# A change to a kernel

A Trainium2 kernel in raw Bass. Each change is traced through the code before it is run; then its result is given, and at the end why.

## The inputs

The reference program's inputs, by name, type and shape:

~~~text
L0_attn_x: float32 [8, 512, 256]
L0_attn_w_qkv: float32 [256, 768]
L0_attn_b_qkv: float32 [768]
L0_attn_w_out: float32 [256, 256]
L0_attn_b_out: float32 [256]
L0_ffn_wqkv: float32 [2, 256, 1536]
L0_ffn_q_scale: float32 [2, 64]
L0_ffn_k_scale: float32 [2, 64]
L0_ffn_wo: float32 [2, 512, 256]
L0_ffn_ln_g: float32 [2, 256]
L0_ffn_ln_b: float32 [2, 256]
L0_ffn_w1: float32 [2, 256, 1364]
L0_ffn_b1: float32 [2, 1364]
L0_ffn_w2: float32 [2, 682, 256]
L0_ffn_b2: float32 [2, 256]
~~~

## The kernel

This version passes the check below. Parts that the changes do not touch are left out, as marked.

~~~python
from contextlib import ExitStack
from dataclasses import dataclass
import numpy as np
import concourse.bass as bass
from concourse import mybir
F32 = mybir.dt.float32
F32R = mybir.dt.float32r
BF16 = mybir.dt.bfloat16
ALU = mybir.AluOpType
ACT = mybir.ActivationFunctionType
AX = mybir.AxisListType
P = 128
NEG = -1.0e30
MADE = 15
LN_EPS = 1e-5
NB, S, DM = 8, 512, 256
TB = S // P
KT = DM // P
AH, AD = 16, 16
HP = 4
AG = AH // HP
FH, FD = 8, 64
INNER = FH * FD
HID = 682
DEPTH = 2
def wait_apart(eng, K, sem, value):
    if not isinstance(value, int):
        value = eng.snap(eng.to_reg(value))
        eng.wait_ge(K["made"], MADE)
    eng.wait_ge(sem, value)
def constants(nc, ctx):
    sb = lambda name, shape, dt: ctx.enter_context(nc.sbuf_tensor(name, shape, dt))
    return {
# ... lines 34 to 39 left out
        "made": ctx.enter_context(nc.semaphore("const_made")),
    }
def make_constants(pool, k):
    made = k["made"]
    pool.memset(k["ident"][:, :], 0.0).then_inc(made, 1)
    pool.wait_ge(made, 1)
    pool.affine_select(out=k["ident"][:, :], in_=k["ident"][:, :], compare_op=ALU.not_equal, fill=1.0, base=0,
                       pattern=[[-1, P]], channel_multiplier=1).then_inc(made, 1)
    pool.memset(k["identb"][:, :], 0.0).then_inc(made, 1)
    pool.memset(k["window"][:, :, :], 0.0).then_inc(made, 1)
    pool.memset(k["window_sw"][:, :, :], 0.0).then_inc(made, 1)
    pool.wait_ge(made, 5)
    pool.affine_select(out=k["identb"][:, :], in_=k["identb"][:, :], compare_op=ALU.not_equal, fill=1.0, base=0,
                       pattern=[[-1, P]], channel_multiplier=1).then_inc(made, 1)
    for m, n, sign in ((k["window"], 1, -1), (k["window"], 0, 1)):
        pool.affine_select(out=m[:, n, :], in_=m[:, n, :], compare_op=ALU.is_ge, fill=NEG, base=0,
                           pattern=[[sign, P]], channel_multiplier=-sign).then_inc(made, 1)
    for at in (0, P // 2):
        pool.wait_ge(made, 8 + 4 * at // P)
        m = k["window_sw"][at:at + P // 2]
        pool.affine_select(out=m[:, 0, :], in_=m[:, 0, :], compare_op=ALU.is_ge, fill=NEG, base=at - P // 2,
                           pattern=[[1, P]], channel_multiplier=-1).then_inc(made, 1)
        pool.affine_select(out=m[:, 1, :], in_=m[:, 1, :], compare_op=ALU.is_ge, fill=NEG, base=P // 2 - at,
                           pattern=[[-1, P]], channel_multiplier=1).then_inc(made, 1)
    pool.wait_ge(made, 12)
    pool.memset(k["half"][:, :], -0.5).then_inc(made, 1)
    pool.memset(k["least"][:, 0:1], -1e-24).then_inc(made, 1)
    pool.memset(k["least"][:, 1:2], 1e-24).then_inc(made, 1)
    pool.wait_ge(made, MADE)
class Stage:
    def __init__(self, steps, ahead, opening, base, **engines):
        self.steps, self.ahead, self.opening, self.base, self.engines = steps, ahead, opening, base, engines
# ... lines 72 to 107 left out
PLACES = [
    dict(w=0, work=32768, xt=69632, Q=77888, K=98368, V=114752, rots=122944, xr=127040, negm=131136, mrow=135232,
         PT=140352, PS=156736, rr=162880, pick=166976, zt=172096, zh=180288, zl=188480, wo=196672),
    dict(w=131136, work=163968, xt=155712, Q=100416, K=0, V=16384, rots=200832, xr=94976, negm=40960, mrow=45056,
         PT=50688, PS=67072, rr=73216, pick=93696, zt=77312, zh=85504, zl=32768, wo=122944)]
class ZeroRows:
    def __init__(self, nc, ctx, rows):
        self.rows, self.tile = rows, ctx.enter_context(nc.sbuf_tensor("zero_row", [NB, DM // 4], F32))
        self.made, self.out = ctx.enter_context(nc.semaphore("zero_set")), ctx.enter_context(nc.semaphore("zero_out"))
    def set(self, dve):
        dve.memset(self.tile[:, :], 0.0).then_inc(self.made, 1)
    def store(self, sp):
        sp.wait_ge(self.made, 1)
# ... lines 121 to 125 left out
def first_attention(nc, ctx, K, at, banks, scr, w, xin, rows_out, zeros, ahead, x, w_qkv, b_qkv, w_out, b_out, dst):
    sb = lambda name, shape, dt=F32: ctx.enter_context(nc.sbuf_tensor("a_" + name, shape, dt))
    put = lambda offset, name, shape, dt=F32: at(offset, "a_" + name, shape, dt)
    sem = lambda name: ctx.enter_context(nc.semaphore("a_" + name))
# ... lines 130 to 134 left out
    part_f = put(65536, "part_f", [P, 2, S])
    qk_hi, qk_lo = put(49152, "qk_hi", [P, 4, S], F32R), put(57344, "qk_lo", [P, 4, S], F32R)
    ODD, SHIFT = 64, 63
    Q, Kk = put(77888, "Q", [P, AH // 2, S + P], F32R), put(98368, "K", [P, AH // 2, S], F32R)
    tri = put(205888, "tri", [P, 2, P], BF16)
    V = put(114752, "V", [P, TB, AH, 32])
    negm = sb("negm", [P, TB, AH])
# ... lines 142 to 148 stand in the diff
    NC = S // 32
    ot, on = put(196672, "ot", [P, NC, 32]), put(198720, "on", [P, NC, 32], F32R)
    zn, rc = put(200768, "zn", [P, NC, AD]), sb("rc", [P, NC])
    ztf = put(201792, "ztf", [P, S])
    zt = put(172096, "zt", [P, AG, S], F32R)
    xr = put(188480, "xr", [P, TB, DM])
    y, out = put(192576, "y", [P, TB, DM]), rows_out
    st, mv = sb("st", [P, TB, 6]), sb("mv", [P, TB, 2])
    ve, rs, nb, half = sb("ve", [P, TB]), sb("rs", [P, TB]), sb("nb", [P, TB]), K["half"]
    FB = banks.single[0:2]
# ... lines 159 to 163 left out
    MX = banks.double
    SC = banks.single[2:4]
# ... lines 166 to 168 left out
    x_in, front_full, front_free = sem("x_in"), sem("front_full"), sem("front_free")
    lo_done, v_done, xhi_done, xlo_done = sem("lo_done"), sem("v_done"), sem("xhi_done"), sem("xlo_done")
    parts_out = [sem(f"parts_out{n}") for n in range(2)]
# ... lines 172 to 181 left out
    out_done, stored = sem("out_done"), ahead.ready
    NF, NE = 10, 4
# ... lines 184 to 186 left out
    STEPS = parse("""
# ... lines 188 to 195 left out
    FIRST = [s for s in STEPS if s[0][0] == "f"]
    def sync(sp):
# ... lines 198 to 208 left out
        def do(name, i, b):
            if name == "f_x":
                if not isinstance(b, int):
                    sp.wait_ge(front_full, (b - 1) * NF + 2)
                    sp.dma_start(xin[:, :, :], x[b].rearrange("(t p) d -> p t d", p=P)).then_inc(x_in, 16)
            elif name == "f_qe":
                sp.wait_ge(front_free, b * NE + 1 + i)
                sp.dma_start(scr[b, 0, P * i:P * i + P], qk_hi[:, i, :].bitcast(F32)).then_inc(parts_out[i // 2], 16)
                sp.wait_ge(lo_done, b * 4 + 1 + i)
                sp.dma_start(scr[b, 1, P * i:P * i + P], qk_lo[:, i, :].bitcast(F32)).then_inc(parts_out[i // 2], 16)
            elif name == "f_load":
                wait_apart(sp, K, parts_out[i // 2], b * 64 + 64)
# ... lines 221 to 226 left out
                for t, dst_t, order in ((t0, Q, (0, 0, 1)), (t0 + 1, Kk, (0, 1, 0))):
                    for slot, part in enumerate(order):
# ... lines 229 to 232 left out
                                .then_inc(stacked[i], 16)
            elif name in ("mt", "f_mt"):
                sp.wait_ge(mrow_done, b * AG + i + 1)
                for hh in range(2):
                    at = ODD * hh + SHIFT
                    for p in range(PG):
# ... lines 239 to 247 stand in the diff
                sp.wait_ge(front_full, NB * NF)
                sp.wait_ge(stored, 16)
                ahead.first(sp)
            elif name == "nwo":
                sp.wait_ge(o_full, NB * AG)
                ahead.load_wo(sp)
            elif name == "end" and isinstance(b, int):
                sp.wait_ge(out_done, NB * TB)
                sp.dma_start(dst[NB - 1, 1:1 + S].rearrange("(t p) d -> p t d", p=P), out[:, :, :])\
                    .then_inc(ahead.last, 16)
                zeros.done(sp)
        return do
    def gpsimd(pool):
# ... lines 261 to 265 left out
        for n, at in enumerate((0, ODD)):
# ... lines 267 to 270 left out
        for n, at in enumerate((32, ODD + 32)):
            pool.memset(Kk[at:at + 32, :, :].bitcast(F32), 1.0).then_inc(stacks_set, 1)
            pool.wait_ge(stacks_set, n + 1)
        def do(name, i, b):
            if name == "xr":
                pool.wait_ge(y_done, b * TB)
                pool.dma_start(xr[:, :, :], x[b].rearrange("(t p) d -> p t d", p=P)).then_inc(xr_in, 16)
            elif name == "f_qe":
                pool.wait_ge(front_free, b * NE + 1 + i)
                pool.wait_ge(parts_out[i // 2], b * 64)
                pool.tensor_tensor(qk_lo[:, i, :], part_f[:, i % 2, :], qk_hi[:, i, :], ALU.subtract)\
                    .then_inc(lo_done, 1)
            elif name in ("ms", "f_ms"):
# ... lines 284 to 289 left out
            elif name == "z1" and i < AG - 1:
                wait_apart(pool, K, norm, b * 8 + 2 * i + 2)
                pool.tensor_copy(on[:, :, 0:AD], zn[:, :, :]).then_inc(zn_split, 1)
                pool.wait_ge(zn_split, b * 8 + 2 * i + 1)
                pool.tensor_tensor(on[:, :, AD:2 * AD], zn[:, :, :], on[:, :, 0:AD], ALU.subtract)\
# ... lines 295 to 303 left out
            elif name == "end" and not isinstance(b, int):
# ... lines 305 to 307 left out
        return do
    def scalar(act):
        nc.scalar.preload_act_table_set("natural_log_exp_and_others")
        def do(name, i, b):
            if name == "f_xe":
                for h in range(KT):
                    act.wait_ge(front_full, b * NF + h + 1)
# ... lines 315 to 320 stand in the diff
                    act.wait_ge(b_loaded, 64)
            elif name == "f_qe":
                act.wait_ge(front_full, b * NF + 3 + i)
                act.wait_ge(parts_out[i // 2], b * 64)
                nc.scalar.activation(qk_hi[:, i, :], QK_IN[i][:, :], ACT.Identity,
                                     bias=bqk[:, i:i + 1])
                act.wait_ge(lo_done, b * 4 + max(i - 1, 0))
# ... lines 328 to 332 left out
            elif name == "z3":
# ... lines 334 to 337 left out
            elif name == "end":
# ... lines 339 to 343 left out
            elif name in ("mt", "f_mt"):
# ... lines 345 to 347 left out
            elif name in ("st", "f_st"):
# ... lines 349 to 356 left out
            elif name == "ns":
                act.wait_ge(front_full, NB * NF)
                ahead.high(act, ahead_raw, i)
        return do
    def vector(dve):
# ... lines 362 to 366 left out
        def do(name, i, b):
# ... lines 368 to 389 left out
            elif name == "f_v":
                dve.wait_ge(b_loaded, 64)
                dve.wait_ge(v_set, 2)
                dve.wait_ge(front_full, b * NF + 7 + i)
# ... lines 394 to 408 left out
            elif name == "z1":
# ... lines 410 to 414 left out
                if i == AG - 1:
                    dve.wait_ge(norm, b * 8 + 2 * i + 2)
                    dve.tensor_copy(on[:, :, 0:AD], zn[:, :, :]).then_inc(zn_split, 1)
# ... lines 418 to 425 left out
            elif name == "out":
# ... lines 427 to 433 left out
                dve.bn_stats(st[:, i, :], y[:, i, :]).then_inc(stats, 1)
# ... lines 435 to 442 left out
    def tensor(pe):
# ... lines 444 to 450 left out
        def do(name, i, b):
            if name == "f_x":
                pe.wait_ge(x_in, b * 16 + 16)
                for h in range(KT):
# ... lines 455 to 459 left out
                    if isinstance(b, int):
                        pe.wait_ge(K["made"], 2)
# ... lines 462 to 464 left out
                    m.then_inc(front_full, 1)
            elif name == "f_qk":
# ... lines 467 to 481 left out
                m.then_inc(front_full, 1)
            elif name == "f_v":
# ... lines 484 to 500 left out
                m.then_inc(front_full, 1)
            elif name in ("sm", "f_sm"):
# ... lines 503 to 509 left out
                if i == 0:
                    pe.wait_ge(tri_set, 4)
                    pe.wait_ge(K["made"], MADE)
# ... lines 513 to 565 left out
            elif name == "pv":
# ... lines 567 to 596 left out
                for g in range(AG):
                    pe.matmul(Y_IN[i][:, 0:DM], zt[:, g, tok], wo_hi[:, g, :],
                              start=(g == 0), stop=False)
                    m = pe.matmul(Y_IN[i][:, 0:DM], zt[:, g, tok], wo_lo[:, g, :],
                                  start=False, stop=(g == AG - 1))
                m.then_inc(y_full, 1)
        return do
# ... lines 604 to 610 stand in the diff
        self.nc, self.x, self.wqkv, self.wo_w, self.w = nc, x, wqkv, wo_w, w
        self.w_hi, self.w_lo = (t[:, :].rearrange("p (k n) -> p k n", k=KT) for t in w)
        self.wo_hi, self.wo_lo = (at(place["wo"] + 4096 * n, f"lw{lay}_wo{n}", [P, INNER // P, DM], F32R)
                                  for n in range(2))
        self.wo = at(place["rr"], f"lw{lay}_wo_raw", [P, INNER // P, DM], F32)
        self.xin = xin
        self.x_in, self.loaded, self.hi_done, self.lo_done = sem("x_in"), sem("loaded"), sem("hi_done"), sem("lo_done")
# ... lines 618 to 633 left out
    def low(self, dve, raw, n):
        dve.wait_ge(self.hi_done, n + 1)
        if n < KT:
            dve.tensor_tensor(self.w_lo[:, n, :], raw[n], self.w_hi[:, n, :], ALU.subtract).then_inc(self.lo_done, 1)
        else:
            dve.tensor_tensor(self.wo_lo[:, :, :], self.wo[:, :, :], self.wo_hi[:, :, :], ALU.subtract)\
                .then_inc(self.lo_done, 1)
def local_attention(nc, ctx, K, at, place, banks, sem, lay, before, own, ahead, rows_out, x, q_scale, k_scale, rot, dst):
    sb = lambda name, shape, dt=F32: ctx.enter_context(nc.sbuf_tensor(f"l{lay}_" + name, shape, dt))
    put = lambda spot, name, shape, dt=F32, off=0: at(place[spot] + off, f"l{lay}_" + name, shape, dt)
    w_hi, w_lo, wo_hi, wo_lo, xin, x_in = own.w_hi, own.w_lo, own.wo_hi, own.wo_lo, own.xin, own.x_in
# ... lines 645 to 647 left out
    t1, t2 = put("work", "t1", [P, 2, 2, INNER]), put("work", "t2", [P, 2, 2, INNER], off=8192)
    qk = put("work", "qk", [P, TB, 2, INNER], off=16384)
# ... lines 650 to 656 left out
    pick = put("pick", "pick", [P, 2, P], F32R)
    V = put("V", "V", [P, TB, INNER])
    ones = put("pick", "ones", [P, FD], off=1024)
# ... lines 660 to 662 left out
    zt = put("zt", "zt", [P, INNER // P, S])
    zh, zl = put("zh", "zh", [P, INNER // P, S], F32R), put("zl", "zl", [P, INNER // P, S], F32R)
    xr, out = put("xr", "xr", [P, TB, DM]), rows_out
    FB = [banks.double[0][:, n, :] for n in range(2)]
    MX = [banks.double[1][:, n, :] for n in range(2)]
    SC = banks.single[0:2]
    OB, SB = banks.single[2:4]
    YB = [OB, SB]
    base, end = lay * NB, lay * NB + NB
# ... lines 672 to 674 left out
    front_full, hi_done = sem("front_full"), sem("hi_done")
# ... lines 676 to 685 left out
    xr_in, stored = sem("xr_in"), ahead.ready
    NF, QK_AT, T_AT, V_AT = 22, 2, 10, 18
    FREED = V_AT
    PAIRS, UNITS = FH // 2, FH // 2 * TB // 2
    STEPS = parse("""
        f_x:0 f_xe:0 st:0 sm:4 f_qk:0 f_qe:0 st:1 f_qk:1 ps:0 f_qe:1 f_iv:0 f_qk:2 sm:5 f_qe:2 st:2 f_qk:3
        f_qe:3 sm:6 pv:0 f_qk:4 f_iv:1 f_qe:4 f_qk:5 f_qe:5 sm:7 sv:0 z:0 st:3 f_qk:6 ps:1 f_iv:2 f_qe:6 zn:0
        mt:1 f_qk:7 f_qe:7 st:4 f_iv:3 pv:1 st:5 ps:2 sv:1 z:1 st:6 zn:1 f_t:0 f_te:0 zs:0 pv:2 sv:2 f_sm:0
        f_t:1 zs:1 z:2 f_te:1 st:7 zn:2 f_sm:1 f_t:2 pv:3 f_te:2 f_sm:2 ps:3 f_t:3 sv:3 f_te:3 f_sm:3 xr:0 zs:2
        z:3 f_v:0 zn:3 zs:3 f_v:1 f_v:2 f_mt:0 f_v:3 out:0""")
# ... lines 696 to 702 stand in the diff
                    sp.wait_ge(signal, count)
                for w in range(2):
                    for c in range(2):
                        sp.dma_start(rots[:, w, c, :, :], rot[w, c].rearrange("(t p) d -> p t d", p=P))\
                            .then_inc(rots_in, 16)
            elif name == "f_x":
                if not isinstance(b, int):
                    sp.wait_ge(front_full, (b - 1) * NF + 2)
                    sp.wait_ge(own.ready, 16 * NB - 16)
                    sp.wait_ge(own.last, 16)
                    sp.dma_start(xin[:, :, :], x[b - base].rearrange("(t p) d -> p t d", p=P)).then_inc(x_in, 16)
            elif name == "xr":
                sp.wait_ge(y_done, b * TB)
                sp.wait_ge(own.ready, 16 * NB - 16)
                sp.wait_ge(own.last, 16)
                sp.dma_start(xr[:, :, :], x[b - base].rearrange("(t p) d -> p t d", p=P)).then_inc(xr_in, 16)
            elif name == "nw":
# ... lines 720 to 725 stand in the diff
                sp.wait_ge(y_done, end * TB)
                sp.dma_start(dst[NB - 1, 1:1 + S].rearrange("(t p) d -> p t d", p=P), out[:, :, :])\
                    .then_inc(ahead.last, 16)
        return do
# ... lines 730 to 735 stand in the diff
                pool.wait_ge(*before.tables)
                pool.memset(ones[:, :], 1.0).then_inc(pick_zero, 1)
                pool.memset(pick[:, :, :].bitcast(F32), 0.0).then_inc(pick_zero, 1)
                pool.wait_ge(pick_zero, 2 * lay + 2)
                for hh in range(2):
                    for pp in range(2):
                        r = FD * hh + LOW * pp
                        pool.memset(pick[r:r + 1, pp, :].bitcast(F32), 1.0).then_inc(pick_set, 1)
                pool.wait_ge(pick_set, 4 * lay + 4)
            elif name == "f_qe":
# ... lines 746 to 749 left out
            elif name == "f_iv":
# ... lines 751 to 758 left out
            elif name == "ps":
# ... lines 760 to 763 left out
            elif name == "zs":
# ... lines 765 to 770 left out
            elif name == "nz":
                pool.wait_ge(front_full, end * NF)
                ahead.zero(pool)
            elif name == "nm":
                ahead.mix(pool)
        return do
    def scalar(act):
# ... lines 778 to 785 stand in the diff
                        .then_inc(hi_done, 1)
            elif name == "f_qe":
                w = i % 2
                act.wait_ge(front_full, b * NF + QK_AT + i + 1)
                if not (isinstance(b, int) and i < 2):
                    act.wait_ge(ss_raw, b * 8 + i - 1)
                nc.scalar.activation(sq[:, w, :], FB[w][:, :], ACT.Square).then_inc(sq_done, 1)
            elif name == "f_iv":
# ... lines 794 to 804 left out
            elif name == "f_v":
                if isinstance(b, int) and i == 0:
                    act.wait_ge(*before.values)
                act.wait_ge(front_full, b * NF + V_AT + i + 1)
                nc.scalar.activation(V[:, i, :], FB[i % 2][:, :], ACT.Identity).then_inc(v_done, 1)
            elif name == "f_te":
                if isinstance(b, int) and i == 0:
                    act.wait_ge(*before.queries)
                for w, dst_t in enumerate((QH, KH)):
                    act.wait_ge(front_full, b * NF + T_AT + 2 * i + w + 1)
                    nc.scalar.activation(dst_t[:, i, 0:S], FB[w][:, :], ACT.Identity).then_inc(hi_done, 1)
            elif name in ("mt", "f_mt"):
                act.wait_ge(mt_full, b * 2 + i + 1)
                nc.scalar.activation(mrow[:, i, 0:S], SB[:, :], ACT.Identity).then_inc(mrow_done, 1)
            elif name == "st":
# ... lines 820 to 841 left out
    def vector(dve):
# ... lines 843 to 855 left out
        def do(name, i, b):
            if name == "rot":
                rotary_factors()
            elif name == "set":
                dve.wait_ge(*before.queries)
                dve.wait_ge(*before.values)
# ... lines 862 to 911 left out
            elif name == "out":
                dve.wait_ge(xr_in, b * 16 + 16)
                dve.wait_ge(own.ready, 16 * NB - 16)
                dve.wait_ge(own.last, 16)
# ... lines 916 to 923 left out
    def tensor(pe):
# ... lines 925 to 935 left out
        def do(name, i, b):
            if name == "banks":
                pe.wait_ge(*before.scores)
            elif name == "f_x":
                pe.wait_ge(x_in, (b - base) * 16 + 16)
                if isinstance(b, int):
                    pe.wait_ge(*before.front)
                for h in range(KT):
# ... lines 944 to 948 left out
                    m.then_inc(front_full, 1)
            elif name == "f_qk":
                w, tok = i % 2, slice(P * (i // 2), P * (i // 2) + P)
                pe.wait_ge(own.lo_done, KT)
# ... lines 953 to 961 left out
                m.then_inc(front_full, 1)
            elif name == "f_t":
                pe.wait_ge(rotated, b * 8 + 8)
                for w in range(2):
# ... lines 966 to 969 left out
                    m.then_inc(front_full, 1)
            elif name == "f_v":
# ... lines 972 to 979 left out
                m.then_inc(front_full, 1)
            elif name in ("sm", "f_sm"):
# ... lines 982 to 984 left out
                if name == "f_sm" and i == 0 and isinstance(b, int):
                    pe.wait_ge(*before.maxima)
# ... lines 987 to 996 left out
            elif name in ("mt", "f_mt"):
# ... lines 998 to 1001 left out
                elif name == "f_mt":
                    pe.wait_ge(*before.sums)
# ... lines 1004 to 1063 left out
            elif name == "out":
                pe.wait_ge(zl_done, b * PAIRS + PAIRS)
                pe.wait_ge(own.lo_done, KT + 1)
# ... lines 1067 to 1075 left out
    left = Left(front=(v_done, end * TB), maxima=(max_done, 2 * end * UNITS), scores=(exp_done, 2 * end * UNITS),
                sums=(y_done, end * TB), queries=(sc_full, 2 * end * UNITS))
    return Stage(STEPS, FIRST, FIRST, base, sync=sync, gpsimd=gpsimd, scalar=scalar, vector=vector, tensor=tensor), left
class FeedForwardWeights:
    def __init__(self, nc, ctx, lay, at, place, w, h, x, ln_g, ln_b, w1_w, b1_w, w2_w, b2_w):
        sem = lambda name: ctx.enter_context(nc.semaphore(f"mw{lay}_" + name))
        sb = lambda name, shape: ctx.enter_context(nc.sbuf_tensor(f"mw{lay}_" + name, shape, F32))
        self.nc, self.h, self.x = nc, h, x
        self.ln_g, self.ln_b, self.w1_w, self.b1_w, self.w2_w, self.b2_w = ln_g, ln_b, w1_w, b1_w, w2_w, b2_w
        self.NF = HID // P
# ... lines 1086 to 1089 left out
        put = lambda spot, off, name, shape, dt=F32: at(place[spot] + off, f"mw{lay}_" + name, shape, dt)
# ... lines 1091 to 1095 left out
        self.w2 = put("work", 11776, "w2", [P, NT, DM])
# ... lines 1097 to 1100 left out
        self.mix_set, self.hi_done, self.lo_done = sem("mix_set"), sem("hi_done"), sem("lo_done")
# ... lines 1102 to 1106 left out
    def load(self, sp):
        NF, NT, TAIL, AT, b1 = self.NF, self.NT, self.TAIL, self.AT, self.b1
# ... lines 1109 to 1115 left out
        for at in (0, AT):
            sp.dma_start(self.w2[at:at + TAIL, NF, :], self.w2_w[full:HID]).then_inc(self.w2_loaded, 16)
        sp.dma_start(self.w2[TAIL:TAIL + 1, NF, :], self.b2_w.unsqueeze(0)).then_inc(self.w2_loaded, 16)
# ... lines 1119 to 1125 left out
    def zero(self, pool):
        pool.memset(self.w2[:, self.NF, :], 0.0).then_inc(self.w2_zero, 1)
        pool.memset(self.mix_raw[:, :, :], 0.0).then_inc(self.mix_zero, 1)
    def mix(self, pool):
        NF, TAIL, AT, MIX = self.NF, self.TAIL, self.AT, self.MIX
# ... lines 1131 to 1134 left out
    def high(self, act, n):
# ... lines 1136 to 1139 left out
        else:
# ... lines 1141 to 1146 left out
            copy(self.w2_hi[:, 0:NF, :], self.w2[:, 0:NF, :], ACT.Copy).then_inc(self.hi_done, 1)
            copy(self.w2_hi[0:MIX, NF, :], self.w2[0:MIX, NF, :], ACT.Copy).then_inc(self.hi_done, 1)
    def low(self, dve, n):
        gam = self.gam
        if n < KT:
            dve.wait_ge(self.hi_done, n + 1)
            dve.scalar_tensor_tensor(out=self.w_lo[:, n, :], in0=self.w_raw[:, n, :], scalar=gam[:, n:n + 1],
                                     in1=self.w_hi[:, n, :], op0=ALU.mult, op1=ALU.subtract).then_inc(self.lo_done, 1)
        else:
            for k in range(KT):
                dve.wait_ge(self.hi_done, KT + k + 1)
                dve.scalar_tensor_tensor(out=self.mix_lo[:, k, :], in0=self.mix_raw[:, k, :], scalar=gam[:, k:k + 1],
                                         in1=self.mix_hi[:, k, :], op0=ALU.mult, op1=ALU.subtract)\
                    .then_inc(self.lo_done, 1)
            dve.wait_ge(self.hi_done, 2 * KT + 2)
            NF, MIX = self.NF, self.MIX
            dve.tensor_tensor(self.w2_lo[:, 0:NF, :], self.w2[:, 0:NF, :], self.w2_hi[:, 0:NF, :], ALU.subtract)\
                .then_inc(self.lo_done, 1)
            dve.tensor_tensor(self.w2_lo[0:MIX, NF, :], self.w2[0:MIX, NF, :], self.w2_hi[0:MIX, NF, :], ALU.subtract)\
                .then_inc(self.lo_done, 1)
def feed_forward(nc, ctx, K, at, place, raw_at, banks, sem, lay, before, own, ahead, rows_out, x, residual, dst):
    sb = lambda name, shape, dt=F32: ctx.enter_context(nc.sbuf_tensor(f"m{lay}_" + name, shape, dt))
    put = lambda spot, off, name, shape, dt=F32: at(place[spot] + off, f"m{lay}_" + name, shape, dt)
    last = residual is not None
    base, end = lay * NB, lay * NB + NB
    NF, TAIL, AT, MIX, NT = own.NF, own.TAIL, own.AT, own.MIX, own.NT
    w_raw, mix_raw, b1, bet, h, h_in = own.w_raw, own.mix_raw, own.b1, own.bet, own.h, own.h_in
    w_hi, w_lo, mix_hi, mix_lo, w2_hi, w2_lo = own.w_hi, own.w_lo, own.mix_hi, own.mix_lo, own.w2_hi, own.w2_lo
    if ahead is not None:
        ahead_raw = at(raw_at, f"m{lay}_ahead_raw", [P, KT, 3 * INNER], F32)
    hn = put("work", 32256, "hn", [P, TB, DM])
    st, mv = sb("st", [P, TB, 6]), sb("mv", [P, TB, 2])
# ... lines 1179 to 1183 left out
    xr = put("work", 4096, "xr", [P, TB, DM])
# ... lines 1185 to 1188 left out
    FB = [banks.double[0][:, n, :] for n in range(2)]
    AB = [[banks.double[1][:, n, :] for n in range(2)], banks.single[0:2]]
    WB = [b[:, :].rearrange("p (t d) -> p t d", t=2) for b in banks.single[2:4]]
# ... lines 1192 to 1194 left out
    normed, turned, hi_done, lo_done = sem("normed"), sem("turned"), sem("hi_done"), sem("lo_done")
    w1_done, gate_done, hid_done = sem("w1_done"), sem("gate_done"), sem("hid_done")
    upper_done, lower_done, tail_done = sem("upper_done"), sem("lower_done"), sem("tail_done")
    w2_done, y_done, xr_in, res_in, stored = (
        sem("w2_done"), sem("y_done"), sem("xr_in"), sem("res_in") if last else None,
        sem("stored") if last else ahead.ready)
    last_stored = sem("last_stored") if last else ahead.last
# ... lines 1202 to 1205 left out
    STEPS = parse("""
        f_n:0 w1:2 h:2 f_m:0 w2:0 w1:3 w2:1 w1:4 h:3 h:4 f_in:0 xr:0 f_t:0 w1:5 w2:2 h:5 w2:3 w2:4 f_te:0 w2:5
        y:0 f_w1:0 f_h:0 f_w1:1 fin:0 f_h:1""")
    FIRST = [s for s in STEPS if s[0] in ("f_n", "f_m", "f_in", "f_t", "f_te", "f_w1", "f_h")]
    def sync(sp):
        def do(name, i, b):
            if name == "f_in":
                sp.wait_ge(normed, b * TB)
                sp.wait_ge(own.ready, 16 * NB - 16)
                sp.wait_ge(own.last, 16)
                own.load_h(sp, b - base)
            elif name == "banks":
                sp.wait_ge(own.lo_done, 2 * KT + 2)
                sp.wait_ge(bias_full, lay + 1)
            elif name == "xr":
                sp.wait_ge(y_done, b * TB)
                sp.wait_ge(own.ready, 16 * NB - 16)
                sp.wait_ge(own.last, 16)
                sp.dma_start(xr[:, :, :], x[b - base, 1:1 + S].rearrange("(t p) d -> p t d", p=P))\
                    .then_inc(xr_in, 16)
                if last:
# ... lines 1227 to 1232 stand in the diff
                sp.wait_ge(stored, 16)
                ahead.first(sp)
            elif name == "nwo":
                sp.wait_ge(w2_done, end * NT)
                ahead.load_wo(sp)
            elif name == "fin" and isinstance(b, int):
                if last:
                    sp.wait_ge(out_done, NB * TB)
                else:
                    sp.wait_ge(y_done, end * TB)
                sp.dma_start(dst[NB - 1].rearrange("(t p) d -> p t d", p=P), out[:, :, :])\
# ... lines 1244 to 1247 left out
    def gpsimd(pool):
        def do(name, i, b):
            if name == "set":
                pool.wait_ge(*before.queries)
                pool.memset(hid_hi[:, NF, :].bitcast(F32), 1.0).then_inc(ones_set, 1)
            elif name == "f_n":
# ... lines 1254 to 1260 left out
            elif name in ("h", "f_h") and i < NF:
# ... lines 1262 to 1264 left out
            elif name == "xr" and last:
                pool.wait_ge(xr_in, b * 16 + 16)
                pool.wait_ge(res_in, (b - base) * 16 + 16)
                pool.tensor_tensor(xr[:, :, :], xr[:, :, :], res[:, :, :], ALU.add).then_inc(res_done, 1)
# ... lines 1269 to 1280 left out
            elif name == "fin" and last:
                pool.wait_ge(stored, 16 * NB - 16)
        return do
    def scalar(act):
        def do(name, i, b):
# ... lines 1286 to 1310 left out
            elif name in ("h", "f_h"):
                rows = P if i < NF else TAIL
                act.wait_ge(hid_done, b * NT + i + 1)
                if name == "f_h" and isinstance(b, int) and i == 0:
                    act.wait_ge(*before.queries)
                if not isinstance(b, int) or b > 0:
                    act.wait_ge(w2_done, b * NT + (i + 1 - NT if name == "f_h" else 0))
# ... lines 1318 to 1324 left out
    def vector(dve):
        def do(name, i, b):
            if name == "w":
                dve.wait_ge(bias_full, lay + 1)
                dve.wait_ge(own.loaded, 80)
# ... lines 1330 to 1336 left out
            elif name == "f_n":
# ... lines 1338 to 1340 left out
                for t in range(TB):
                    dve.bn_stats(st[:, t, :], h[:, t, :]).then_inc(stats, 1)
# ... lines 1343 to 1346 left out
            elif name == "f_te":
                for k in range(KT):
                    dve.wait_ge(hi_done, b * KT + k + 1)
                    dve.tensor_tensor(ht_lo[:, k, :], FB[k][:, :], ht_hi[:, k, :], ALU.subtract)\
                        .then_inc(lo_done, 1)
# ... lines 1352 to 1368 left out
            elif name == "y":
                if not last:
                    dve.wait_ge(xr_in, b * 16 + 16)
                    dve.wait_ge(own.ready, 16 * NB - 16)
                    dve.wait_ge(own.last, 16)
# ... lines 1374 to 1389 left out
            elif name == "fin" and last:
                dve.wait_ge(rstd2_done, 2 * (b - base) + 2)
                dve.wait_ge(own.ready, 16 * NB - 16)
                dve.wait_ge(own.last, 16)
# ... lines 1394 to 1397 left out
            elif name == "ns":
                ahead.low(dve, [ahead_raw[:, k, :] for k in range(KT)], i)
        return do
    def tensor(pe):
# ... lines 1402 to 1405 left out
        def do(name, i, b):
            if name == "banks":
                pe.wait_ge(*before.sums)
            elif name == "w":
                pe.wait_ge(*before.maxima)
                pe.wait_ge(own.mix_set, 2)
                pe.wait_ge(own.loaded, 80)
# ... lines 1413 to 1422 left out
            elif name == "f_t":
                pe.wait_ge(normed, b * TB + TB)
                if isinstance(b, int):
                    pe.wait_ge(*before.front)
                for k in range(KT):
                    if not isinstance(b, int):
                        pe.wait_ge(lo_done, b * KT + k - 1)
                    for t in range(TB):
                        m = pe.transpose(FB[k][:, P * t:P * t + P], hn[:, t, P * k:P * k + P],
# ... lines 1432 to 1439 stand in the diff
                        pe.wait_ge(bias_done, 2 * lay + 2)
                    else:
                        pe.wait_ge(*before.scores)
                pe.wait_ge(hid_done, b * NT + max(i - 1, 0))
                if i < NF:
                    for f in range(KT):
                        if i == 0 and f == KT - 1:
                            pe.wait_ge(lo_done, b * KT + KT)
# ... lines 1448 to 1456 left out
            elif name == "w2":
                if i == 0:
                    pe.wait_ge(own.lo_done, 2 * KT + 2)
# ... lines 1460 to 1482 left out
    left = Left(front=(lo_done, end * KT), maxima=(hid_done, end * NT - 1), scores=(hid_done, end * NT),
                sums=(y_done, end * TB), queries=(w1_done, end * NT), values=(w1_done, end * NT),
                tables=(w2_done, end * NT))
    return Stage(STEPS, FIRST, (), base, sync=sync, gpsimd=gpsimd, scalar=scalar, vector=vector, tensor=tensor), left
def rotary():
# ... lines 1488 to 1491 left out
    freqs = np.concatenate([freqs, freqs], -1)
    base = (half + np.float32(0.4 * FD)) / np.float32(1.4 * FD)
    power = (t - np.float32(S // 2)) / np.float32(P // 2)
    scale = base[None, :].astype(np.float64) ** power[:, None].astype(np.float64)
    scale = np.concatenate([scale, scale], -1)
    cos, sin = np.cos(freqs.astype(np.float64)), np.sin(freqs.astype(np.float64))
# ... lines 1498 to 1533 stand in the diff
         "L0_ffn_q_scale", "L0_ffn_k_scale", "L0_ffn_wo", "L0_ffn_ln_g", "L0_ffn_ln_b", "L0_ffn_w1", "L0_ffn_b1",
         "L0_ffn_w2", "L0_ffn_b2", "rot"]
def program(nc, t, out):
    dram = lambda name, shape: nc.dram_tensor(name, shape, F32, kind="Internal").ap()
    scr = dram("qk_parts", [NB, 2, 4 * P, S])
    after_first = dram("after_first", [NB, S + 1, DM])
    after_attn = [dram(f"after_attn{i}", [NB, S + 1, DM]) for i in range(DEPTH)]
    after_layer = dram("after_layer", [NB, S + 1, DM])
    with ExitStack() as ctx:
        K = constants(nc, ctx)
        zeros = ZeroRows(nc, ctx, after_attn)
        banks = Banks(nc, ctx)
        start = -(-nc.sbuf_base // 32) * 32
        ctx.enter_context(nc.sbuf_tensor("room", [P, ROOM // 4], F32))
        at = lambda offset, name, shape, dt: nc.alloc_sbuf_tensor_at(name, shape, dt, offset=start + offset)
        xin, rows_out = at(24576, "xin", [P, TB, DM], F32), at(28672, "rows_out", [P, TB, DM], F32)
        w = [[at(PLACES[i]["w"] + 12288 * n, f"w{i}{n}", [P, KT * 3 * INNER], F32R) for n in range(2)]
# ... lines 1551 to 1557 left out
        stage, left = first_attention(nc, ctx, K, at, banks, scr, w[0], xin, rows_out, zeros, local[0], t["L0_attn_x"],
# ... lines 1559 to 1561 left out
        for i in range(DEPTH):
            stage, left = local_attention(nc, ctx, K, at, PLACES[i], banks, shared(nc, ctx, "l_", local_sems), i, left,
                                          local[i], feed[i], rows_out, inputs[i][:, 1:], t["L0_ffn_q_scale"][i],
                                          t["L0_ffn_k_scale"][i], t["rot"], after_attn[i])
            stages.append(stage)
            last = i == DEPTH - 1
            stage, left = feed_forward(nc, ctx, K, at, PLACES[i], None if last else PLACES[i + 1]["work"] + 16384, banks,
                                       shared(nc, ctx, "m_", feed_sems), i, left, feed[i],
# ... lines 1570 to 1597 left out
~~~

## The check

Each version is built for the chip and then run in the instruction-level simulator with its race detector on. The run must end, and the outputs must be finite and agree with the reference within bounds. A version can fail by a data race, a semaphore race, a deadlock, NaN or inf, wrong values, a read of memory that it has not written, or a refusal by the build. The simulator fills memory that was never written with NaN and refuses most reads of bytes that still belong to an earlier tile.

## Change 1, to the kernel above

~~~diff
--- before.py
+++ after.py
@@ -142,7 +142,7 @@
     mrow = put(122944, "mrow", [HP, AG, S], F32R)
     QOFF = [0, 512, 896, 1152]
     PT = put(131136, "PT", [P, 2, HP, 1280])
-    ahead_raw = [t[:, 0:3, :].rearrange("p m s -> p (m s)").bitcast(F32) for t in (qk_hi, qk_lo)]
+    ahead_raw = [put(offset, f"ahead{k}", [P, 3 * INNER])[:, :] for k, offset in enumerate((40960, 69632))]
     room = PT[:, 0].rearrange("p h q -> p (h q)")
     w_raw = room[:, 0:KT * 3 * DM].rearrange("p (k n) -> p k n", k=KT)
     wo = room[:, KT * 3 * DM:KT * 3 * DM + AG * DM].rearrange("p (g n) -> p g n", g=AG)
@@ -239,9 +239,6 @@
                         sp.dma_start(Q[at:at + 1, PG * i + p, 0:S].bitcast(F32),
                                      mrow[2 * p + hh:2 * p + hh + 1, i, :].bitcast(F32)).then_inc(m_in[i], 16)
             elif name == "nw":
-                for n in range(2):
-                    sp.wait_ge(parts_out[n], NB * 64)
-                sp.wait_ge(lo_done, NB * 4)
                 ahead.load(sp, ahead_raw)
                 zeros.store(sp)
             elif name == "nx":
@@ -315,6 +312,7 @@
                     nc.scalar.activation(xt_hi[:, h, :], FB[h][:, :], ACT.Identity)\
                         .then_inc(xhi_done, 1)
                 if isinstance(b, int):
+                    act.wait_ge(K["made"], MADE)
                     for kt in range(KT):
                         act.wait_ge(w_loaded[kt], 16)
                         nc.scalar.activation(w_hi[:, kt, :], w_raw[:, kt, :], ACT.Copy).then_inc(w_split, 1)
@@ -604,7 +602,7 @@
     left = Left(front=(max_done, NB * MU), maxima=(max_done, NB * MU), scores=(y_done, NB * TB),
                 sums=(exp_done, 2 * NB * EU), queries=(sc_full, 2 * NB * EU), values=(o_full, NB * AG),
                 tables=(o_full, NB * AG), rots=((m_in[0], NB * 64), (m_in[1], NB * 64)))
-    return Stage(STEPS, FIRST, FIRST, 0, sync=sync, gpsimd=gpsimd, scalar=scalar, vector=vector, tensor=tensor), left
+    return Stage(STEPS, FIRST, FIRST + [("nw", 0)], 0, sync=sync, gpsimd=gpsimd, scalar=scalar, vector=vector, tensor=tensor), left
 class LocalWeights:
     def __init__(self, nc, ctx, lay, at, place, w, xin, x, wqkv, wo_w):
         sem = lambda name: ctx.enter_context(nc.semaphore(f"lw{lay}_" + name))
@@ -696,7 +694,7 @@
     FIRST = [s for s in STEPS if s[0][0] == "f"]
     def sync(sp):
         def do(name, i, b):
-            if name == "rot":
+            if name == "rl":
                 sp.dma_start(scales[:, 0, :], q_scale.partition_broadcast(P)).then_inc(rots_in, 16)
                 sp.dma_start(scales[:, 1, :], k_scale.partition_broadcast(P)).then_inc(rots_in, 16)
                 for signal, count in before.rots:
@@ -720,6 +718,7 @@
                 sp.wait_ge(front_full, end * NF)
                 ahead.load(sp)
             elif name == "nx":
+                sp.wait_ge(front_full, end * NF)
                 sp.wait_ge(stored, 16)
                 ahead.load_h(sp, 0)
             elif name == "out" and isinstance(b, int):
@@ -730,6 +729,7 @@
     def gpsimd(pool):
         def do(name, i, b):
             if name == "edge":
+                pool.wait_ge(own.lo_done, KT)
                 pool.memset(xt_hi[:, 1, 0:1].bitcast(F32), 0.0).then_inc(small, 1)
                 pool.memset(xt_lo[:, 1, 0:1].bitcast(F32), 0.0).then_inc(small, 1)
             elif name == "pick":
@@ -778,8 +778,9 @@
         def do(name, i, b):
             if name == "tab":
                 nc.scalar.preload_act_table_set("natural_log_exp_and_others")
-                act.wait_ge(K["made"], MADE)
             elif name == "f_xe":
+                if isinstance(b, int):
+                    act.wait_ge(own.lo_done, KT)
                 for h in range(KT):
                     act.wait_ge(front_full, b * NF + h + 1)
                     nc.scalar.activation(xt_hi[:, h, h:S + h], FB[h][:, :], ACT.Identity)\
@@ -1227,6 +1228,7 @@
                     sp.dma_start(res[:, :, :], residual[b - base, 1:1 + S]
                                  .rearrange("(t p) d -> p t d", p=P)).then_inc(res_in, 16)
             elif name == "nw":
+                sp.wait_ge(*before.sums)
                 ahead.load(sp, [ahead_raw[:, k, :] for k in range(KT)])
             elif name == "nx":
                 sp.wait_ge(normed, end * TB)
@@ -1432,8 +1434,10 @@
                                          K["ident"][:, :])
                     m.then_inc(turned, 1)
             elif name in ("w1", "f_w1"):
-                if i == 0:
+                if i == NF:
                     pe.wait_ge(own.lo_done, 2 * KT)
+                elif i == 0:
+                    pe.wait_ge(own.lo_done, KT)
                     pe.wait_ge(lo_done, b * KT + 1)
                 if name == "f_w1" and isinstance(b, int):
                     if i == 0:
@@ -1498,36 +1502,27 @@
     return np.stack([np.stack([cos * scale, sin * scale]), np.stack([cos / scale, sin / scale])]).astype(np.float32)
 JOINS = [
     parse("""
-        nw:0 sm:27 st:8 mt:2 st:9 pv:0 st:10 sm:28 sm:29 st:11 sm:30 st:12 ns:0 ms:2 sm:31 z0:0 st:13 xr:0 st:14 mt:3
-        ms:3 z1:0 pv:1 nx:0 st:15 st:16 st:17 ms:4 st:18 ns:1 st:19 z2:0 st:20 st:21 ms:5 z0:1 st:22 z1:1 z3:0 st:23 pv:2
-        ms:6 z2:1 ms:7 z0:2 z1:2 pv:3 z0:3 z3:1 z2:2 z1:3 z3:2 z2:3 z3:3 nwo:0 ns:2 out:0 out:1 out:2 out:3 end:0
-        +rot:0 +tab:0 +edge:0 +set:0 +pick:0
-        +f_x:0 +f_xe:0 +f_qk:0 +f_qe:0 +f_qk:1 +f_qe:1 +f_iv:0 +f_qk:2 +f_qe:2 +f_qk:3
-            +f_qe:3 +f_qk:4 +f_iv:1 +f_qe:4 +f_qk:5 +f_qe:5 +f_qk:6 +f_iv:2 +f_qe:6
-            +f_qk:7 +f_qe:7 +f_iv:3 +f_t:0 +f_te:0 +f_sm:0
-            +f_t:1 +f_te:1 +f_sm:1 +f_t:2 +f_te:2 +f_sm:2 +f_t:3 +f_te:3 +f_sm:3
-            +f_v:0 +f_v:1 +f_v:2 +f_mt:0 +f_v:3 +banks:0"""),
+        nx:0 +rl:0 sm:27 st:8 mt:2 st:9 pv:0 st:10 sm:28 ns:0 sm:29 st:11 sm:30 st:12 ns:1 ms:2 sm:31 +edge:0 z0:0 st:13
+        xr:0 st:14 mt:3 +f_x:0 ms:3 z1:0 pv:1 +f_xe:0 st:15 st:16 +rot:0 +f_qk:0 st:17 +f_qe:0 ms:4 st:18 +f_qk:1 st:19
+        +f_qe:1 z2:0 st:20 +f_iv:0 st:21 +f_qk:2 ms:5 z0:1 st:22 +f_qe:2 z1:1 z3:0 st:23 +f_qk:3 pv:2 +f_qe:3 ms:6 z2:1
+        +f_iv:1 ms:7 z0:2 z1:2 +f_qk:4 pv:3 +f_qe:4 z0:3 z3:1 +f_qk:5 z2:2 z1:3 z3:2 z2:3 +f_qe:5 +f_iv:2 z3:3 +f_qk:6
+        nwo:0 out:0 +f_qe:6 out:1 +f_qk:7 out:2 out:3 +f_qe:7 +f_iv:3 end:0 +pick:0 +set:0 ns:2 +f_t:0 +f_te:0 +f_sm:0
+        +f_t:1 +f_te:1 +f_sm:1 +f_t:2 +f_te:2 +f_sm:2 +f_t:3 +f_te:3 +f_sm:3 +f_v:0 +f_v:1 +f_v:2 +f_mt:0 +f_v:3
+        +banks:0"""),
     parse("""
-        nw:0 st:0 sm:4 st:1 ps:0 sm:5 st:2 sm:6 pv:0 sm:7 sv:0 z:0 st:3 ps:1 nz:0 zn:0
-            mt:1 st:4 pv:1 st:5 ps:2 sv:1 z:1 st:6 zn:1 zs:0 ns:0 pv:2 sv:2 nx:0
-            zs:1 z:2 st:7 zn:2 pv:3 ps:3 nm:0 sv:3 zs:2 ns:1 xr:0
-            z:3 zn:3 zs:3 ns:2 out:0 +set:0
-        +f_n:0 +f_m:0 +w:0 +f_t:0 +f_te:0 +f_w1:0 +f_h:0 +f_w1:1 +f_h:1 +banks:0"""),
+        nx:0 nz:0 nw:0 st:0 sm:4 +f_n:0 st:1 ps:0 sm:5 st:2 sm:6 pv:0 +f_m:0 sm:7 sv:0 z:0 st:3 ps:1 zn:0 mt:1 +f_t:0 st:4
+        +f_te:0 pv:1 st:5 ps:2 sv:1 z:1 nm:0 +w:0 st:6 zn:1 zs:0 ns:0 pv:2 sv:2 zs:1 z:2 st:7 zn:2 pv:3 ps:3 +set:0 sv:3
+        zs:2 ns:1 z:3 zn:3 zs:3 +f_w1:0 +f_w1:1 ns:2 out:0 +f_h:0 +f_h:1 +banks:0 +nw:0"""),
     parse("""
-        nw:0 w1:2 h:2 w2:0 w1:3 w2:1 w1:4 h:3 h:4 xr:0 w1:5 w2:2 h:5 nx:0 ns:0 ns:1 w2:3 w2:4 w2:5 nwo:0
-            y:0 fin:0 ns:2
-        +rot:0 +tab:0 +edge:0 +set:0 +pick:0
-        +f_x:0 +f_xe:0 +f_qk:0 +f_qe:0 +f_qk:1 +f_qe:1 +f_iv:0 +f_qk:2 +f_qe:2 +f_qk:3
-            +f_qe:3 +f_qk:4 +f_iv:1 +f_qe:4 +f_qk:5 +f_qe:5 +f_qk:6 +f_iv:2 +f_qe:6
-            +f_qk:7 +f_qe:7 +f_iv:3 +f_t:0 +f_te:0 +f_sm:0
-            +f_t:1 +f_te:1 +f_sm:1 +f_t:2 +f_te:2 +f_sm:2 +f_t:3 +f_te:3 +f_sm:3
-            +f_v:0 +f_v:1 +f_v:2 +f_mt:0 +f_v:3 +banks:0"""),
+        nx:0 +rl:0 w1:2 +edge:0 h:2 ns:0 w2:0 w1:3 ns:1 +f_x:0 +f_xe:0 w2:1 +rot:0 w1:4 h:3 +f_qk:0 h:4 xr:0 +f_qe:0 w1:5
+        +f_qk:1 +tab:0 +f_qe:1 w2:2 h:5 +f_iv:0 +f_qk:2 w2:3 +f_qe:2 +f_qk:3 w2:4 +f_qe:3 +f_iv:1 w2:5 +f_qk:4 nwo:0 y:0
+        +f_qe:4 fin:0 +f_qk:5 +f_qe:5 +f_iv:2 ns:2 +pick:0 +set:0 +f_qk:6 +f_qe:6 +f_qk:7 +f_qe:7 +f_iv:3 +f_t:0 +f_te:0
+        +f_sm:0 +f_t:1 +f_te:1 +f_sm:1 +f_t:2 +f_te:2 +f_sm:2 +f_t:3 +f_te:3 +f_sm:3 +f_v:0 +f_v:1 +f_v:2 +f_mt:0 +f_v:3
+        +banks:0"""),
     parse("""
-        nw:0 st:0 sm:4 st:1 ps:0 sm:5 st:2 sm:6 pv:0 sm:7 sv:0 z:0 st:3 ps:1 nz:0 zn:0
-            mt:1 st:4 pv:1 st:5 ps:2 sv:1 z:1 st:6 zn:1 zs:0 ns:0 pv:2 sv:2 nx:0
-            zs:1 z:2 st:7 zn:2 pv:3 ps:3 nm:0 sv:3 zs:2 ns:1 xr:0
-            z:3 zn:3 zs:3 ns:2 out:0 +set:0
-        +f_n:0 +f_m:0 +w:0 +f_t:0 +f_te:0 +f_w1:0 +f_h:0 +f_w1:1 +f_h:1 +banks:0"""),
+        nx:0 nz:0 nw:0 st:0 sm:4 +f_n:0 st:1 ps:0 sm:5 st:2 sm:6 pv:0 +f_m:0 sm:7 sv:0 z:0 st:3 ps:1 zn:0 mt:1 +f_t:0 st:4
+        +f_te:0 pv:1 st:5 ps:2 sv:1 z:1 nm:0 +w:0 st:6 zn:1 zs:0 ns:0 pv:2 sv:2 zs:1 z:2 st:7 zn:2 pv:3 ps:3 +set:0 sv:3
+        zs:2 ns:1 z:3 zn:3 zs:3 +f_w1:0 +f_w1:1 ns:2 out:0 +f_h:0 +f_h:1 +banks:0"""),
     parse("""w1:2 h:2 w2:0 w1:3 w2:1 w1:4 h:3 h:4 xr:0 w1:5 w2:2 h:5 w2:3 w2:4 w2:5 y:0 fin:0"""),
 ]
 NAMES = ["L0_attn_x", "L0_attn_w_qkv", "L0_attn_b_qkv", "L0_attn_w_out", "L0_attn_b_out", "L0_ffn_wqkv",
~~~

### Trace

Step 1. The hunks in order.
- `ahead_raw` in first attention leaves `qk_hi`/`qk_lo` for two new [128, 1536] F32 tiles at 40960 and 69632.
- SP's `nw` loses its waits on `parts_out` and `lo_done`.
- ACT's opening `f_xe` gains a wait on `K["made"]`.
- Stage 0's opening gains `nw:0`.
- Local attention: the loads of `rot` become `rl`; `nx` waits for `front_full`; pool's `edge` and ACT's first `f_xe` wait for `own.lo_done` KT; `tab` loses its `made` wait.
- Feed-forward: `nw` waits `before.sums`; PE's `w1` waits KT at i = 0 and 2*KT at i = NF.
- `JOINS` is interleaved: `+tab` leaves join 0, and `+nw` moves into join 1.

Step 2. Bytes of the new tiles. 3 * 512 * 4 = 6144, so they span 40960..47104 and 69632..75776. `part_f` spans 65536..69632, `qk_hi` begins at 49152 and `Q` at 77888. None of these overlaps. The declarations in the omitted lines 130-134 are not visible, so an unseen tile in either hole cannot be excluded. The printed tiles leave 32768..49152, 69632..77888 and 180288..188480, which is ample for two 8 KiB pairs (x and output weights) beside both holes.

Step 3. Does loading in the opening need the removed waits? They protected reads of `qk_hi`/`qk_lo`, which are no longer destinations. Later, local `qk` covers 49152..65536, the same bytes. Its first writes follow `+f_qk`, behind PE's `+f_x` wait `before.front` = `(max_done, NB * MU)`. Those maxima need the stacked loads, which SP issues only after `parts_out[i // 2], b * 64 + 64`. The chain covers both stores of each part.

Step 4. Who overwrites the raw tiles? The second lies under layer 0's xt (69632..77888). Pool's `edge` and ACT's `f_xe` both wait `own.lo_done` >= 2, incremented by DVE after `low` reads `raw[n]`; `low` also follows `hi_done`, so ACT's read is finished. The first lies under `t2` (32768 + 8192 = 40960). PE's `f_qk` waits `own.lo_done, KT`, and rotation uses its results. Both reuses are closed.

Step 5. `rl` early in join 0. `rots` covers 122944..127040. `mrow` has 2048 bytes per group, so it overlaps groups 0 and 1 only. `before.rots` waits `m_in[0]` and `m_in[1]` to reach 8 * 64 = 512. Each group issues 2 * 2 DMAs of 16, or 64 per batch. Only `mt:2` and `mt:3` remain in the join, so groups 0 and 1 have been issued and SP does not wait for its own later work. Groups 2 and 3 lie at 127040 and above, outside `rots`.

Step 6. PSUM in join 0. Local `FB` is `banks.double[0]`, first attention's `MX`. `+f_x:0` stands after `sm:31` and waits for all maxima. `SC` is `single[2:4]`, which the local front touches only in `f_mt`, behind PE's wait on `before.sums`. Banks for the z and y steps are in omitted lines; the `Left` entry `scores=(y_done, NB * TB)` places y on single banks.

Step 7. Constants and tables. ACT now waits `MADE` = 15 once in stage 0, and pool reaches 15 without depending on ACT. Join 0 omits `tab`, but `natural_log_exp_and_others` was preloaded at the start of stage 0. In join 2 `+tab` follows `w1:5`. The Trainium skill's ScalarE page says the back end puts a load before every activation that needs one, so a displaced preload would cost only time.

Step 8. Join 1, early `nx`, `nz` and `+f_n`. `hn` covers 65024..69120, overlapping the end of `qk` at 65536. `nx` and `nz` wait `front_full` >= end * NF, so the transposes that read `qk` have completed. `f_n` takes its data from `h`, which is loaded behind that wait. `nz` now precedes `nw` on its own engine, and both use the same threshold; `w2` at 44544..50688 is free by then.

Step 9. `+w:0` before `st:6`. PE waits `max_done` 2 * end * UNITS. `sm:7` is already issued and DVE's maxima for it come earlier in the list, so no cycle arises. `mix_set` comes from `nm:0`, placed just before, and `loaded` from SP's `nw:0` near the start. `+set` waits `sc_full` after `st:7`, which is before it.

Step 10. PE `w1`. NF = 682 // 128 = 5. At i = 0 the wait is own.lo_done 2, supplied by `ns:0` and `ns:1`, both before `+f_w1:0`. Chunks 0 to 4 take `w_hi`/`w_lo` if the `i < NF` branch is as printed; the tail at i = 5 waits for 4, which covers `mix_lo`. The wait `lo_done, b * KT + 1` stays under i == 0.

Step 11. `+nw:0` in join 1. Its raw tile covers 163968 + 16384 = 180352, for 12288 bytes, to 192640, over layer 0's zh and zl (180288..196672). `before.sums` is `(y_done, end * TB)`, reached after the output matmuls read zh and zl. The tile then has to remain untouched through the feed-forward loop. The printed feed-forward tiles are at work + 4096, + 11776 and + 32256, far below; others are left out.

Step 12. Does `+edge:0` in join 2 deadlock? Pool waits for DVE's `ns:1`, while pool's own `h:2` stands behind it. DVE passes `h:2`, `w2:0` and `w1:3` first. PE's `w1:3` asks `hid_done` for b * NT + 2, produced by chunks 0 and 1. `w2:0` and `w2:1` use `h:0` and `h:1`, issued in the previous round. The steady list has `w1:3` and `w1:4` before `h:3`, so at least two hidden slots exist and chunk 3 need not await pool's `h:2`. No cycle is visible, though the DVE waits are omitted.

Step 13. Layer 1's front during feed-forward. xt is at 155712..163968 and t1/t2 reach 180352. `qk` at 180352..196736 covers the raw tile, guarded by `own.lo_done` again. `rl` there writes `rots` at 200832..204928 with no printed guard from `Left`. Layer 0's `wo_lo` (200768..204864) was last read before `y_done` of local attention. SP passed that count at `+nw`, so this order holds.

Step 14. Weighing. No printed line shows a fault. The riskiest new access is the whole-loop residence of `ahead_raw`, with its reuse as xt closed by `act.wait_ge(own.lo_done, KT)` and pool's matching line. Unseen tiles and the `small` counter's thresholds remain the doubt, with a race the likeliest alternative. The forecast is a pass.

Verdict before the run: it passes the check (chance of passing: 74 in 100).

### Result

The version deadlocked.

~~~text
DeadlockException: Deadlock detected!
simulate(): machine quiescent with 42 timeline(s) still parked — deadlock:
  core 0 I-1366: parked on SemWait { wait: SyncWait { sync_type: semaphore, id: 225, ant_name: Some("m_var_done"), wait_mode: sem_ge_reg, wait_value: None, wait_reg: Some("Pool_Pool_tmp_1360_snap_1362") }, receive_overhead_ns: 35 }
  core 0 I-2867: parked on SemWait { wait: SyncWait { sync_type: semaphore, id: 231, ant_name: Some("m_w1_done"), wait_mode: sem_ge_reg, wait_value: None, wait_reg: Some("Activation_tmp_2863") }, receive_overhead_ns: 4 }
  core 0 I-4593: parked on SemWait { wait: SyncWait { sync_type: semaphore, id: 220, ant_name: Some("l_xr_in"), wait_mode: sem_ge_imm, wait_value: Some(128), wait_reg: None }, receive_overhead_ns: 11 }
  core 0 I-642: parked on SemWait { wait: SyncWait { sync_type: semaphore, id: 219, ant_name: Some("l_y_done"), wait_mode: sem_ge_imm, wait_value: Some(32), wait_reg: None }, receive_overhead_ns: 0 }
  core 0 I-8188: parked on SemWait { wait: SyncWait { sync_type: semaphore, id: 219, ant_name: Some("l_y_done"), wait_mode: sem_ge_imm, wait_value: Some(29), wait_reg: None }, receive_overhead_ns: 29 }
[cut]
~~~

## Trying a fix

The printed part of the message, which is cut, shows a wait for `l_xr_in` >= 128 and two for `l_y_done`, at 32 and 29. In local attention's `out`, DVE waits `xr_in` for b * 16 + 16, which is 128 at b = 7. Only SP's `xr` step adds those 16s, one per batch. The old joins 1 and 3 hold `xr:0` between `ns:1` and `z:3`; the rewritten ones omit it. Seven loads give 112, so DVE never adds y number 29, and SP's final store, which asks 8 * TB = 32, cannot start. The `m_` waits are likely consequences. A repair must issue the eighth load before `out`. The old place keeps it behind `nx` and `nw` on SP. Join 3 would stop layer 1 likewise; joins 0, 2 and 4 keep `xr:0`.

~~~diff
--- before.py
+++ after.py
@@ -1513,5 +1513,5 @@
         nx:0 nz:0 nw:0 st:0 sm:4 +f_n:0 st:1 ps:0 sm:5 st:2 sm:6 pv:0 +f_m:0 sm:7 sv:0 z:0 st:3 ps:1 zn:0 mt:1 +f_t:0 st:4
         +f_te:0 pv:1 st:5 ps:2 sv:1 z:1 nm:0 +w:0 st:6 zn:1 zs:0 ns:0 pv:2 sv:2 zs:1 z:2 st:7 zn:2 pv:3 ps:3 +set:0 sv:3
-        zs:2 ns:1 z:3 zn:3 zs:3 +f_w1:0 +f_w1:1 ns:2 out:0 +f_h:0 +f_h:1 +banks:0 +nw:0"""),
+        zs:2 ns:1 xr:0 z:3 zn:3 zs:3 +f_w1:0 +f_w1:1 ns:2 out:0 +f_h:0 +f_h:1 +banks:0 +nw:0"""),
     parse("""
         nx:0 +rl:0 w1:2 +edge:0 h:2 ns:0 w2:0 w1:3 ns:1 +f_x:0 +f_xe:0 w2:1 +rot:0 w1:4 h:3 +f_qk:0 h:4 xr:0 +f_qe:0 w1:5
@@ -1523,5 +1523,5 @@
         nx:0 nz:0 nw:0 st:0 sm:4 +f_n:0 st:1 ps:0 sm:5 st:2 sm:6 pv:0 +f_m:0 sm:7 sv:0 z:0 st:3 ps:1 zn:0 mt:1 +f_t:0 st:4
         +f_te:0 pv:1 st:5 ps:2 sv:1 z:1 nm:0 +w:0 st:6 zn:1 zs:0 ns:0 pv:2 sv:2 zs:1 z:2 st:7 zn:2 pv:3 ps:3 +set:0 sv:3
-        zs:2 ns:1 z:3 zn:3 zs:3 +f_w1:0 +f_w1:1 ns:2 out:0 +f_h:0 +f_h:1 +banks:0"""),
+        zs:2 ns:1 xr:0 z:3 zn:3 zs:3 +f_w1:0 +f_w1:1 ns:2 out:0 +f_h:0 +f_h:1 +banks:0"""),
     parse("""w1:2 h:2 w2:0 w1:3 w2:1 w1:4 h:3 h:4 xr:0 w1:5 w2:2 h:5 w2:3 w2:4 w2:5 y:0 fin:0"""),
 ]
~~~

With both entries back, `xr_in` reaches 128 in layer 0 and its counterpart in layer 1, so DVE's `out` and SP's final store can proceed. The load waits only for the seventh batch's y and for stores issued earlier, so it adds no cycle. The other step names and indices of the rewritten joins match the old lists, apart from the intended moves. A race in the interleaved joins, over tiles in left-out lines, may have been hidden; a pass remains likelier. Chance of passing: 77 in 100.

The patched version passed the check.

The run confirms the cause and both `xr:0` entries together; neither hunk was tested alone, and the patched version was not run on a chip. The patch cures the fault: the eighth load is really issued, no wait is loosened, and none of the interleaving is given up. Between `nw:0` and `out:0` SP has no other step in these joins, so any place between them gives SP the same order.

## Why change 1 failed

A wait is met only by increments that were issued; this rule comes from the code and the message. Before the change, `xr:0` in every list that holds a layer's last `out:0` protected that step. SP's `xr` asks only for the y of earlier batches and for the stores of the stage before, so restoring it brings no wait that cannot be met. A chip would hang too (not run): the Trainium skill's page on debugging hangs names unsatisfiable semaphore waits as a usual cause.

The trace in hindsight. No step compared the steps of each new join with those of the old one. Step 1 sums up `JOINS` as interleaved, with `+tab` leaving join 0 and `+nw` moving into join 1; it misses that `xr:0` leaves joins 1 and 3. Steps 8 to 11 walk join 1 but check only steps that are present, among them `nx`, `nz`, `+f_n`, `+w`, `+set`, `+f_w1`, `+nw`. Apart from the two changes named, the lists were taken for a reordering.

Step 11 says of `before.sums` that it is "reached after the output matmuls read zh and zl". In the failing version layer 0's `y_done` never reaches that count. Step 13 leans on the same count with "SP passed that count at `+nw`", which becomes true only in the patched version. Step 12's finding of no cycle does not touch the fault, since this deadlock needs no cycle, only a missing producer. Step 14's "No printed line shows a fault" is false, and naming a race as the likeliest alternative pointed elsewhere.

To carry over. When a change rewrites hand-ordered step lists, first compare the old and new lists as sets. For each step that vanished, recount the semaphore it raised against the waits of the steps that remain, the last batch included.
